# Rescheduling of the first unit's output-weight loads and centring, and of the first output tile of each unit on the Vector engine

A Trainium2 kernel in raw Bass, reviewed for correctness before it was run.

## The reference

~~~python
import numpy as np
import jax
import jax.numpy as jnp
def _softmax(x, axis=-1):
    return jax.nn.softmax(x, axis=axis)
def _gelu(x):
    return jax.nn.gelu(x, approximate=True)
def _silu(x):
    return jax.nn.silu(x)
def _sigmoid(x):
    return jax.nn.sigmoid(x)
def _layernorm(x, axis=-1, eps=1e-05):
    m = jnp.mean(x, axis=axis, keepdims=True)
    v = jnp.var(x, axis=axis, keepdims=True)
    return (x - m) / jnp.sqrt(v + eps)
def _scatter_add(tgt, idx, src, axis=0):
    return tgt.at[idx].add(src)
def _segment_sum(src, seg, n):
    return jax.ops.segment_sum(src, seg, n)
kernel_name = 'mk_sandwich_d1_jaxref_r8_91a45b'
def setup_inputs(seed: int=0):
    np.random.seed(seed)
    _w = jnp.asarray
    def _L0_attn_setup():
        import jax, jax.numpy as jnp
        import numpy as np
        HIDDEN = 512
        NH = 32
        NKV = 8
        HD = 128
        GS = 128
        BASE = 10000.0
        B, S = (2, 256)
        def _dequant(codes, scales):
            w = codes.astype(jnp.float32) - 8.0
            return w * jnp.repeat(scales, GS, axis=0)
        def _rope(x):
            s, d = (x.shape[2], x.shape[3])
            pos = jnp.arange(s, dtype=jnp.float32)
            inv_freq = 1.0 / BASE ** (jnp.arange(0, d, 2, dtype=jnp.float32) / d)
            f = pos[:, None] * inv_freq[None, :]
            cos = jnp.cos(f)[None, None]
            sin = jnp.sin(f)[None, None]
            xe = x[..., ::2]
            xo = x[..., 1::2]
            re = xe * cos - xo * sin
            ro = xo * cos + xe * sin
            return jnp.stack([re, ro], axis=-1).reshape(x.shape)
        key = jax.random.key(seed)
        ks = jax.random.split(key, 9)
        def codes(k, i, o):
            return jax.random.randint(k, (i, o), 0, 16, dtype=jnp.int32)
        def scales(k, i, o):
            return jax.random.uniform(k, (i // GS, o), dtype=jnp.float32) * 0.02
        return {'hidden_states': jax.random.normal(ks[0], (B, S, HIDDEN), jnp.float32), 'q_codes': codes(ks[1], HIDDEN, NH * HD), 'q_scales': scales(ks[2], HIDDEN, NH * HD), 'k_codes': codes(ks[3], HIDDEN, NKV * HD), 'k_scales': scales(ks[4], HIDDEN, NKV * HD), 'v_codes': codes(ks[5], HIDDEN, NKV * HD), 'v_scales': scales(ks[6], HIDDEN, NKV * HD), 'o_codes': codes(ks[7], NH * HD, HIDDEN), 'o_scales': scales(ks[8], NH * HD, HIDDEN)}
    _L0_attn_in = _L0_attn_setup()
    def _L0_ffn_setup():
        import jax, jax.numpy as jnp
        import numpy as np
        D_MODEL = 512
        D_FF = 1376
        def _dequant_linear(x, w_int, scale):
            return jnp.einsum('bsd,fd->bsf', x, w_int.astype(x.dtype)) * scale
        key = jax.random.key(seed)
        ks = jax.random.split(key, 7)
        x = jax.random.normal(ks[0], (2, 256, D_MODEL), dtype=jnp.float32)
        gate_w = jax.random.randint(ks[1], (D_FF, D_MODEL), -127, 127, dtype=jnp.int32)
        up_w = jax.random.randint(ks[2], (D_FF, D_MODEL), -127, 127, dtype=jnp.int32)
        down_w = jax.random.randint(ks[3], (D_MODEL, D_FF), -127, 127, dtype=jnp.int32)
        gate_s = jax.random.uniform(ks[4], (D_FF,), dtype=jnp.float32) * 0.01 + 0.001
        up_s = jax.random.uniform(ks[5], (D_FF,), dtype=jnp.float32) * 0.01 + 0.001
        down_s = jax.random.uniform(ks[6], (D_MODEL,), dtype=jnp.float32) * 0.01 + 0.001
        return {'x': x, 'gate_w': gate_w, 'gate_s': gate_s, 'up_w': up_w, 'up_s': up_s, 'down_w': down_w, 'down_s': down_s}
    _L0_ffn_in = _L0_ffn_setup()
    _d = {'L0_attn_hidden_states': _L0_attn_in['hidden_states'], 'L0_attn_q_codes': _L0_attn_in['q_codes'], 'L0_attn_q_scales': _L0_attn_in['q_scales'], 'L0_attn_k_codes': _L0_attn_in['k_codes'], 'L0_attn_k_scales': _L0_attn_in['k_scales'], 'L0_attn_v_codes': _L0_attn_in['v_codes'], 'L0_attn_v_scales': _L0_attn_in['v_scales'], 'L0_attn_o_codes': _L0_attn_in['o_codes'], 'L0_attn_o_scales': _L0_attn_in['o_scales'], 'L0_ffn_gate_w': _L0_ffn_in['gate_w'], 'L0_ffn_gate_s': _L0_ffn_in['gate_s'], 'L0_ffn_up_w': _L0_ffn_in['up_w'], 'L0_ffn_up_s': _L0_ffn_in['up_s'], 'L0_ffn_down_w': _L0_ffn_in['down_w'], 'L0_ffn_down_s': _L0_ffn_in['down_s']}
    _x0 = _d['L0_attn_hidden_states']
    _d['L0_attn_hidden_states'] = jax.random.normal(jax.random.fold_in(jax.random.key(seed), 1), (4, 512, 512), dtype=_x0.dtype)
    del _x0
    return _d
def reference(L0_attn_hidden_states, L0_attn_q_codes, L0_attn_q_scales, L0_attn_k_codes, L0_attn_k_scales, L0_attn_v_codes, L0_attn_v_scales, L0_attn_o_codes, L0_attn_o_scales, L0_ffn_gate_w, L0_ffn_gate_s, L0_ffn_up_w, L0_ffn_up_s, L0_ffn_down_w, L0_ffn_down_s):
    def _L0_attn_ref(hidden_states, q_codes, q_scales, k_codes, k_scales, v_codes, v_scales, o_codes, o_scales):
        import jax, jax.numpy as jnp
        import numpy as np
        HIDDEN = 512
        NH = 32
        NKV = 8
        HD = 128
        GS = 128
        BASE = 10000.0
        B, S = (2, 256)
        def _dequant(codes, scales):
            w = codes.astype(jnp.float32) - 8.0
            return w * jnp.repeat(scales, GS, axis=0)
        def _rope(x):
            s, d = (x.shape[2], x.shape[3])
            pos = jnp.arange(s, dtype=jnp.float32)
            inv_freq = 1.0 / BASE ** (jnp.arange(0, d, 2, dtype=jnp.float32) / d)
            f = pos[:, None] * inv_freq[None, :]
            cos = jnp.cos(f)[None, None]
            sin = jnp.sin(f)[None, None]
            xe = x[..., ::2]
            xo = x[..., 1::2]
            re = xe * cos - xo * sin
            ro = xo * cos + xe * sin
            return jnp.stack([re, ro], axis=-1).reshape(x.shape)
        b, s, _ = hidden_states.shape
        q = hidden_states @ _dequant(q_codes, q_scales)
        k = hidden_states @ _dequant(k_codes, k_scales)
        v = hidden_states @ _dequant(v_codes, v_scales)
        q = q.reshape(b, s, NH, HD).transpose(0, 2, 1, 3)
        k = k.reshape(b, s, NKV, HD).transpose(0, 2, 1, 3)
        v = v.reshape(b, s, NKV, HD).transpose(0, 2, 1, 3)
        q = _rope(q)
        k = _rope(k)
        rf = NH // NKV
        k = jnp.repeat(k, rf, axis=1)
        v = jnp.repeat(v, rf, axis=1)
        scale = HD ** (-0.5)
        causal = jnp.tril(jnp.ones((s, s), dtype=bool))
        mask = jnp.where(causal, 0.0, -jnp.inf).astype(q.dtype)
        scores = jnp.einsum('bhqd,bhkd->bhqk', q, k) * scale + mask[None, None]
        attn = jax.nn.softmax(scores, axis=-1)
        out = jnp.einsum('bhqk,bhkd->bhqd', attn, v)
        out = out.transpose(0, 2, 1, 3).reshape(b, s, NH * HD)
        return out @ _dequant(o_codes, o_scales)
    def _L0_ffn_ref(x, gate_w, gate_s, up_w, up_s, down_w, down_s):
        import jax, jax.numpy as jnp
        import numpy as np
        D_MODEL = 512
        D_FF = 1376
        def _dequant_linear(x, w_int, scale):
            return jnp.einsum('bsd,fd->bsf', x, w_int.astype(x.dtype)) * scale
        gate = jax.nn.silu(_dequant_linear(x, gate_w, gate_s))
        up = _dequant_linear(x, up_w, up_s)
        h = gate * up
        return _dequant_linear(h, down_w, down_s)
    x = L0_attn_hidden_states
    x = x + _layernorm(_L0_attn_ref(_layernorm(x, axis=-1), L0_attn_q_codes, L0_attn_q_scales, L0_attn_k_codes, L0_attn_k_scales, L0_attn_v_codes, L0_attn_v_scales, L0_attn_o_codes, L0_attn_o_scales), axis=-1)
    x = x + _layernorm(_L0_ffn_ref(_layernorm(x, axis=-1), L0_ffn_gate_w, L0_ffn_gate_s, L0_ffn_up_w, L0_ffn_up_s, L0_ffn_down_w, L0_ffn_down_s), axis=-1)
    return x
_drawn_inputs = setup_inputs
def setup_inputs(seed=0):
    import zlib
    import numpy as np
    out = dict(_drawn_inputs(seed))
    spreads = {}
    factors = {}
    for name, (base, spread) in spreads.items():
        noise = np.random.default_rng([zlib.crc32(name.encode()), seed]).standard_normal(out[name].shape)
        drawn = base * np.exp(spread * noise) if base else spread * noise
        out[name] = jnp.asarray(drawn.astype(out[name].dtype))
    for name, factor in factors.items():
        out[name] = (out[name] * factor).astype(out[name].dtype)
    return out
~~~

## The kernel before

This version passed the check below.

Parts that the change does not touch are left out, as marked.

~~~python
import math
from contextlib import ExitStack
import concourse.bass as bass
from concourse import mybir
F32 = mybir.dt.float32
F16 = mybir.dt.float16
I32 = mybir.dt.int32
BF16 = mybir.dt.bfloat16
ALU = mybir.AluOpType
ACT = mybir.ActivationFunctionType
AX = mybir.AxisListType.X
P = 128
NB, S, D = 4, 512, 512
NH, NKV, HD = 32, 8, 128
GS = 128
HG = NH // NKV
KT = D // P
TT = S // P
NT = NB * TT
UNITS = NKV * NB
QW, KW = HG * HD, HD
GW = QW + 2 * KW
DFF = 1376
FT = -(-DFF // P)
FLAST = DFF - (FT - 1) * P
CHUNKS = GW // P
CROWS = NKV * CHUNKS
EXACT = 0
TINY = 1e-30
EPS = 1e-5
X_UP = 16.0
W_UP = 1024.0
P_UP = 4096.0
O_UP = 16.0
H_DOWN = 1.0 / 16.0
QK_UP = 16.0
SCORE_SCALE = float(HD) ** -0.5 / (QK_UP * QK_UP)
MASKED = 2.0 ** 30
NO_MINIMUM = 3.0e38
EXP_UP = math.log(P_UP)
GROUPS = ((3,), (2,), (1, 0))
ORDER = (3, 2, 1, 0)
NG = len(GROUPS)
DONE = (1, 2, 4)
S_AT = {3: (0, 0), 2: (1, 0), 1: (2, 0), 0: (2, 256)}
P_AT = {3: 0, 2: 512, 1: 896, 0: 1152}
PW = 1280
BLOCKS = PW // P
RING = 4
FULL = (("K", "Q0"), ("Q1",), ("Q2", "V"), ("Q3",))
LAST = (("Y0",), ("Y1",), ("Y2", "X0"), ("Y3", "X1"))
START = ("K", "Q0", "Q1", "Q2", "V", "Q3")
ROPED = tuple(piece for piece in START if piece != "V")
# ... lines 54 to 57 left out
ENTRIES = len(sequence(FULL))
# ... lines 59 to 75 left out
ROPE_BUF = {"K": 0, "Q0": 1, "Q1": 2, "Q2": 0, "Q3": 2}
BUF_USERS = {buf: tuple(piece for piece in ROPED if ROPE_BUF[piece] == buf) for buf in range(3)}
# ... lines 78 to 90 left out
def layer(nc, x, w_codes, w_scales, o_codes, o_scales,
# ... lines 92 to 94 left out
    with ctx:
        def sem(name):
            return ctx.enter_context(nc.semaphore(name))
        def psum(name, shape):
            return ctx.enter_context(nc.psum_tensor(name, shape, F32))
        def sb(name, shape, dt, where=ctx):
            return where.enter_context(nc.sbuf_tensor(name, shape, dt))
# ... lines 102 to 261 left out
        def _(sp):
# ... lines 263 to 274 left out
                             ).then_inc(w_in[buf], 16)
            def load_w(n, buf):
                if n < KT + 2:
                    after(sp, w_prod, n - 1)
                else:
                    sp.wait_ge(w_lod, n - 1)
                sp.sem_inc(sp_passed)
                load_code(n, buf)
                load_scale(n, buf)
            def load_o(m):
                after(sp, o_cent, m)
                sp.sem_inc(sp_passed)
                H = m & (NH - 1)
                sp.dma_start(o_code[:, :], o_codes[bass.ds(H * P, P), :]).then_inc(o_in, 16)
            def swap_halves(V, vpar, piece):
                buf = ROPE_BUF[piece]
                after(sp, rot_sum, buffer_before(V, piece))
                sp.sem_inc(sp_passed)
                sp.wait_ge(other_done, rope_index(V, piece) + 1)
                sp.sem_inc(sp_passed)
                sp.dma_start(swap[0:64, buf, :], other[64:128, buf, :]).then_inc(swap_in[buf], 16)
                sp.dma_start(swap[64:128, buf, :], other[0:64, buf, :]).then_inc(swap_in[buf], 16)
            def turn_p_hi(n, hp):
                after(sp, oq_ps, n - 1)
                sp.sem_inc(sp_passed)
                sp.wait_ge(p_hid, n + 1)
                sp.sem_inc(sp_passed)
                sp.dma_start_transpose(pt_hi[:, hp, :, :], p_hi[:, :]).then_inc(pt_hi_in, 16)
            def turn_p_lo(n, hp):
                sp.wait_ge(p_lod, n + 1)
                sp.sem_inc(sp_passed)
                sp.dma_start_transpose(pt_lo[:, hp, :, :], p_lo[:, :]).then_inc(pt_lo_in, 16)
            def turn_o(n, hp):
                after(sp, o_ps, (n - 1) * KT)
                sp.sem_inc(sp_passed)
                sp.wait_ge(oq_lod, (n + 1) * TT)
                sp.sem_inc(sp_passed)
                sp.dma_start_transpose(ot[:, hp, :, :], flat(o_parts[:, :, :])).then_inc(ot_in, 16)
            sp.dma_start(scale_rows, w_scales.rearrange("k g (c j) -> (g c) k j", j=P)).then_inc(rows_in, 16)
            sp.dma_start(keep[:, :], keep_in).then_inc(rows_in, 16)
            for i in range(TT):
                sp.dma_start(xs[:, i, :], x[0, i * P:(i + 1) * P, :]).then_inc(x0_in[i], 16)
            load_code(0, 0)
            sp.wait_ge(rows_made, 1)
            sp.dma_start(scratch.rearrange("k g (c j) -> (g c) k j", j=P), scale_rows).then_inc(rows_out_dma, 16)
            sp.dma_start(ident[:, :], ident_in).then_inc(const_in, 16)
            load_code(1, 1)
            sp.dma_start(col_raw, head_scales).then_inc(cols_in, 16)
            sp.wait_ge(rows_out_dma, 16)
            load_scale(0, 0)
            load_scale(1, 1)
            load_w(2, 0)
            load_w(3, 1)
            for t, src in ((cos, cos_t), (sin, sin_t)):
                sp.dma_start(t[:, :], src).then_inc(table_in, 16)
            sp.wait_ge(mask_zero, 1)
            sp.dma_start(mask[:, S - P:], mask_in).then_inc(table_in, 16)
            load_x(1)
            load_w(4, 0)
            swap_halves(0, 0, "K")
            swap_halves(0, 0, "Q0")
            load_x(2)
            load_o(0)
            swap_halves(0, 0, "Q1")
            sp.dma_start(wo_scale[:, :, :], o_scales).then_inc(wo_in, 16)
            swap_halves(0, 0, "Q2")
            load_x(3)
            load_w(5, 1)
            for t, src in ((gate_f, gate_s), (up_f, up_s)):
                sp.dma_start(t[:, :], src).then_inc(sc_in, 16)
            def load_res(t):
                after(sp, m_res, t - 1)
                sp.dma_start(xres[:, t % 2, :], x[t // TT, (t % TT) * P:(t % TT + 1) * P, :]).then_inc(res_in[t % 2], 16)
            def unit(U, r, slots=FULL, first=False, more=True, last=False):
                for h in range(HG):
                    n = U * HG + h
                    if first and h == 0:
                        swap_halves(0, 0, "Q3")
                    else:
                        for V, vpar, piece, bank, taken in made_before(U, r, h, slots):
                            if piece != "V":
                                swap_halves(V, vpar, piece)
                    turn_p_hi(n, h % 2)
                    turn_p_lo(n, h % 2)
                    if not (first and h < 2):
                        turn_o(n - 2, h % 2)
                    if first:
                        load_o(h + 1)
                    elif h == 0 and not last:
                        load_o(U + HG)
                    if h == 3 and more:
                        load_w(U + 6, r)
                    if last:
                        if h == 0:
                            sp.wait_ge(rot_sum, len(ROPED) * UNITS)
                        load_res(h)
            unit(0, 0, first=True)
            unit(1, 1)
            for U in range(2, UNITS - 2):
                unit(U, U % 2)
            unit(UNITS - 2, 0, more=False)
            unit(UNITS - 1, 1, slots=LAST, more=False, last=True)
            turn_o(UNITS * HG - 2, 0)
            turn_o(UNITS * HG - 1, 1)
            sp.dma_start(down_f[:, :], down_s.rearrange("(a d) -> a d", a=1).to_broadcast([P, D])).then_inc(sc_in, 16)
            for c in range(NB):
                if c + 1 < NB:
                    for i in range(TT):
                        load_res((c + 1) * TT + i)
                for i in range(TT):
                    t = c * TT + i
                    sp.wait_ge(out_rdy, t + 1)
                    sp.dma_start(out[t // TT, (t % TT) * P:(t % TT + 1) * P, :], z[:, i, :]).then_inc(out_dma[i], 16)
            for i in range(TT):
                sp.wait_ge(out_dma[i], 16 * NB)
        @block.gpsimd
        def _(pool):
            pool.memset(mask[:, 0:S - P], 0.0).then_inc(mask_zero, 1)
            pool.memset(minus_half[:, :], -0.5).then_inc(half_set, 1)
            pool.wait_ge(half_set, 1)
            def rstd_batch(b):
                pool.wait_ge(ln_ve, b + 1)
                pool.tensor_tensor(rstd[:, :], ve[:, :], minus_half[:, :], ALU.pow).then_inc(ln_rstd, 1)
            def rope_add(V, vpar, piece, taken):
                buf = ROPE_BUF[piece]
                pool.wait_ge(piece_dve, taken)
                pool.sem_inc(pool_passed)
                pool.wait_ge(swap_in[buf], swaps_landed(V, piece))
                pool.sem_inc(pool_passed)
                pool.tensor_tensor(rot[:, buf, :], rot[:, buf, :], swap[:, buf, :], ALU.add).then_inc(rot_sum, 1)
            def rope_low(V, vpar, piece):
                buf = ROPE_BUF[piece]
                hi, lo = (k_hi[:, vpar, :], k_lo[:, vpar, :]) if piece == "K" else \
                    (q_hi[:, int(piece[1]), :], q_lo[:, int(piece[1]), :])
                pool.wait_ge(rot_hi, rope_index(V, piece) + 1)
                pool.sem_inc(pool_passed)
                pool.tensor_tensor(lo, rot[:, buf, :], hi, ALU.subtract).then_inc(rot_lo, 1)
            def p_low(n, hp):
                after(pool, pt_lo_in, 16 * n)
                pool.sem_inc(pool_passed)
                pool.wait_ge(p_hid, n + 1)
                pool.sem_inc(pool_passed)
                pool.tensor_tensor(p_lo[:, :], prob[:, hp, :], p_hi[:, :], ALU.subtract).then_inc(p_lod, 1)
            def dequant(n, buf):
                pool.wait_ge(w_in[buf], 32 * ((n >> 1) + 1))
                pool.sem_inc(pool_passed)
                centred = w_code[:, buf, :].bitcast(F32)
                pool.tensor_scalar(centred, w_code[:, buf, :], -8.0, W_UP, ALU.add, ALU.mult).then_inc(w_centred, 1)
                pool.wait_ge(w_centred, n - KT)
                pool.sem_inc(pool_passed)
                pool.tensor_tensor(w_product(n), centred, w_scale[:, buf, :], ALU.mult).then_inc(w_prod, 1)
            def start_rope(piece):
                rope_add(0, 0, piece, START.index(piece) + 1)
            rstd_batch(0)
            for b in range(2):
                pool.memset(y[:, b, :, :], 0.0).then_inc(y_zero, 1)
            rstd_batch(1)
            start_rope("K")
            rope_low(0, 0, "K")
            start_rope("Q0")
            rope_low(0, 0, "Q0")
            start_rope("Q1")
            rope_low(0, 0, "Q1")
            start_rope("Q2")
            rstd_batch(2)
            rope_low(0, 0, "Q2")
            def power(q):
                pool.wait_ge(m_ve, q + 1)
                pool.tensor_tensor(rstd[:, q % 4:q % 4 + 1], ve[:, q % 4:q % 4 + 1], minus_half[:, 0:1],
                                   ALU.pow).then_inc(m_rstd, 1)
# ... lines 445 to 490 left out
        def _(act):
            def w_high(n, up=1.0):
                act.wait_ge(w_prod, n + 1)
                act.activation(flat(w_hi[:, bass.ds(n & (2 * KT - 1), 1), :]), w_product(n), ACT.Copy,
                               scale=up).then_inc(w_hid, 1)
            def o_centre(m):
                act.wait_ge(o_in, 16 * (m + 1))
                act.activation(flat(wo[:, bass.ds(m & (2 * HG - 1), 1), :]), o_code[:, :], ACT.Copy,
                               bias=-8.0).then_inc(o_cent, 1)
            def x_high(t, bank):
                act.wait_ge(xt_ps, t + 1)
                act.activation(x_hi[:, :, t * P:(t + 1) * P], bank.rearrange("p (k c) -> p k c", k=KT),
                               ACT.Copy, scale=X_UP).then_inc(xt_hi, 1)
            def xt_high(b):
                for t in range(b * TT, (b + 1) * TT):
                    x_high(t, row_bank[t % 3])
            def rope_high(V, vpar, piece):
                buf = ROPE_BUF[piece]
                if piece == "K":
                    dst = k_hi[:, vpar, :]
                    after(act, s_ps, (V - 1) * HG * NG)
                else:
                    dst = q_hi[:, int(piece[1]), :]
                    after(act, s_ps, ((V - 1) * HG + int(piece[1]) + 1) * NG)
                act.wait_ge(rot_sum, rope_index(V, piece) + 1)
                act.activation(dst, rot[:, buf, :], ACT.Copy).then_inc(rot_hi, 1)
            def v_high(V, vpar, bank, taken):
                act.wait_ge(piece_ps, taken)
                after(act, oq_ps, (V - 1) * HG)
                act.activation(v_hi[:, vpar, :], ps_p[:, bank, :], ACT.Copy,
                               scale=O_UP / (X_UP * W_UP)).then_inc(v_hid, 1)
            def exps(n, hp, g):
                first, count = min(GROUPS[g]), len(GROUPS[g])
                act.wait_ge(low_done, n * TT + DONE[g])
                act.activation(exp_bias[:, hp, first:first + count], low[:, hp, first:first + count], ACT.Copy,
                               bias=EXP_UP).then_inc(bias_done, 1)
                act.wait_ge(bias_done, n * NG + g + 1)
                for i in GROUPS[g]:
                    a, w = P_AT[i], (i + 1) * P
                    act.activation(prob[:, hp, a:a + w], prob[:, hp, a:a + w], ACT.Exp,
                                   bias=exp_bias[:, hp, i:i + 1], scale=-1.0,
                                   accum_out=exp_sum[:, hp, i:i + 1]).then_inc(exp_done, 1)
            def p_high(n, hp):
                after(act, pt_hi_in, 16 * n)
                after(act, p_lod, n)
                act.wait_ge(exp_done, (n + 1) * TT)
                act.activation(p_hi[:, :], prob[:, hp, :], ACT.Copy).then_inc(p_hid, 1)
            def o_norm(n, h):
                act.wait_ge(oq_ps, n + 1)
                act.wait_ge(inv_done, n + 1)
                after(act, ot_in, 16 * n)
                for i in range(TT):
                    act.activation(o_hi[:, i * P:(i + 1) * P], ps_o[:, i * P:(i + 1) * P], ACT.Copy,
                                   scale=inv_sum[:, h, i:i + 1]).then_inc(oq_hid, 1)
            def rows_out(t, bank):
                act.wait_ge(y_ps, t + 1)
                act.activation(rows_of(t), bank.rearrange("p (k c) -> p k c", k=KT), ACT.Copy).then_inc(y_read, 1)
            def xn_high(t, bank):
                act.wait_ge(m_xt, t + 1)
                act.activation(x_hi[:, :, t * P:(t + 1) * P], bank.rearrange("p (k c) -> p k c", k=KT),
                               ACT.Copy, scale=X_UP).then_inc(m_xhi, 1)
            w_high(0, W_UP)
            xt_high(0)
            for n in range(1, KT):
                w_high(n, W_UP)
            xt_high(1)
            rope_high(0, 0, "K")
            act.wait_ge(table_in, 48)
            act.mul(mask[:, S - P:], mask[:, S - P:], -MASKED).then_inc(mask_set, 1)
            rope_high(0, 0, "Q0")
            rope_high(0, 0, "Q1")
            for g in range(NG):
                exps(0, 0, g)
            p_high(0, 0)
            v_high(0, 0, START.index("V") % 2, START.index("V") + 1)
            rope_high(0, 0, "Q2")
            o_centre(0)
            w_high(4, W_UP)
            act.wait_ge(wo_in, 16)
            act.mul(wo_scale[:, :, :], wo_scale[:, :, :], 1.0 / O_UP).then_inc(sc_cv, 1)
            def ffn_scales():
                act.wait_ge(sc_in, 32)
                act.mul(gate_f[:, :], gate_f[:, :], 1.0 / X_UP).then_inc(sc_cv, 1)
                act.mul(up_f[:, :], up_f[:, :], H_DOWN / X_UP).then_inc(sc_cv, 1)
            def unit(U, r, slots, last=False, first=False):
                for h in range(HG):
                    n = U * HG + h
                    if first and h:
                        o_centre(h)
                    if not (first and h < 2):
                        o_norm(n - 2, (h - 2) % HG)
                    if h == 3 and not last:
                        after(act, o_ps, outs_before(U) + 4)
                        o_centre(U + HG)
                    if h == 2 and not last:
                        act.wait_ge(piece_ps, pieces_before(U))
                        w_high(U + 5)
                    more = not (last and h == HG - 1)
                    late_rows = first and h < 2
                    def rows_high(i):
                        x_high((2 + h) * TT + i, ps_p[:, bank_of(0, place(FULL, h, f"O{i}")), :])
                    if more:
                        for g in range(NG):
                            exps(n + 1, (h + 1) % 2, g)
                        if late_rows:
                            for i in range(KT - 1):
                                rows_high(i)
                        p_high(n + 1, (h + 1) % 2)
                    if late_rows:
                        rows_high(3)
                    if first and h == 0:
                        rope_high(0, 0, "Q3")
                    else:
                        for V, vpar, piece, bank, taken in made_before(U, r, h, slots):
                            if piece != "V":
                                rope_high(V, vpar, piece)
                    for V, vpar, piece, bank, taken in made(U, r, h, slots):
                        if piece == "V":
                            v_high(V, vpar, bank, taken)
                    for piece in slots[h]:
                        if piece[0] in "XY":
                            (xn_high if piece[0] == "X" else rows_out)(
                                int(piece[1]), ps_p[:, bank_of(r, place(slots, h, piece)), :])
            unit(0, 0, FULL, first=True)
            unit(1, 1, FULL)
            for U in range(2, UNITS - 2):
                unit(U, U % 2, FULL)
            ffn_scales()
            unit(UNITS - 2, 0, FULL)
            unit(UNITS - 1, 1, LAST, last=True)
            o_norm(UNITS * HG - 2, HG - 2)
            o_norm(UNITS * HG - 1, HG - 1)
            xn_high(TT - 2, ps_p[:, 0, :])
            xn_high(TT - 1, ps_p[:, 1, :])
            act.wait_ge(sc_in, 48)
            act.mul(down_f[:, :], down_f[:, :], 1.0 / H_DOWN).then_inc(sc_cv, 1)
            act.wait_ge(sc_cv, 4)
            def hidden_high(c, f):
                j = c * FT + f
                rows = P if f < FT - 1 else FLAST
                act.wait_ge(hid_done, j + 1)
                after(act, d_ps, c * TT)
                act.activation(h_hi[0:rows, f, :], hid[0:rows, j % 2, :], ACT.Copy).then_inc(h_hid, 1)
            for c in range(NB):
                for f in range(FT):
                    j = c * FT + f
                    rows = P if f < FT - 1 else FLAST
                    if c + 1 < NB and f in (0, 2, 4, 6):
                        rows_out((c + 1) * TT + f // 2, turn_bank[0])
                    if c + 1 < NB and f in (4, 6, 8, 10):
                        xn_high((c + 1) * TT + (f - 4) // 2, turn_bank[1])
                    act.wait_ge(g_ps, j + 1)
                    after(act, hid_done, j - 1)
                    act.activation(silu[0:rows, j % 2, :], gu_bank[2 * (j % 2)][0:rows, :], ACT.Silu,
                                   scale=gate_f[0:rows, f:f + 1]).then_inc(silu_done, 1)
                    if f:
                        hidden_high(c, f - 1)
                hidden_high(c, FT - 1)
        @block.tensor
        def _(pe):
            pe.wait_ge(const_in, 16)
            def turn_x(t, bank):
                rows = x_rows(t)
                pe.wait_ge(ln_done, t + 1)
                for k in range(KT):
                    mm = pe.transpose(bank[:, k * P:(k + 1) * P], rows[:, k * P:(k + 1) * P], ident[:, :])
                mm.then_inc(xt_ps, 1)
            def xt(b):
                for t in range(b * TT, (b + 1) * TT):
                    after(pe, xt_lo, t - 2)
                    turn_x(t, row_bank[t % 3])
            def by_half(weights):
                return weights.rearrange("p (g k) w -> p g k w", g=2)
            def project(V, batch, piece, bank):
                a = QW if piece == "K" else int(piece[1]) * HD
                half = (V >> 2) & 1
                x0 = batch * S
                for k in range(KT):
                    if isinstance(V, int) and V == 0:
                        pe.wait_ge(w_hid if k == EXACT else w_lod, k + 1)
                    wh, wl = (flat(by_half(part)[:, bass.ds(half, 1), k, a:a + HD]) for part in (w_hi, w_lo))
                    xh, xl = x_hi[:, k, x0:x0 + S], x_lo[:, k, x0:x0 + S]
                    pe.matmul(ps_p[:, bank, :], wh, xh, start=(k == 0), stop=False)
                    mm = pe.matmul(ps_p[:, bank, :], wh, xl, start=False, stop=False)
                    if k != EXACT:
                        mm = pe.matmul(ps_p[:, bank, :], wl, xh, start=False, stop=(k == KT - 1))
                mm.then_inc(piece_ps, 1)
            def project_v(V, batch, bank):
                half = (V >> 2) & 1
                x0 = batch * S
                a = QW + KW
                for k in range(KT):
                    wh, wl = (flat(by_half(part)[:, bass.ds(half, 1), k, a:a + HD]) for part in (w_hi, w_lo))
                    for i in range(TT):
                        o = ps_p[:, bank, i * HD:(i + 1) * HD]
                        xh, xl = (part[:, k, x0 + i * P:x0 + (i + 1) * P] for part in (x_hi, x_lo))
                        pe.matmul(o, xh, wh, start=(k == 0 and i == 0), stop=False)
                        pe.matmul(o, xh, wl, start=False, stop=False)
                        mm = pe.matmul(o, xl, wh, start=False, stop=(k == KT - 1 and i == TT - 1))
                mm.then_inc(piece_ps, 1)
            def output(U, h, hp, nt, bank):
                w = flat(by_half(wo)[:, bass.ds((U >> 2) & 1, 1), h, nt * P:(nt + 1) * P])
# ... lines 693 to 746 left out
            def unit(U, b, slots, last=False, first=False):
# ... lines 748 to 750 left out
                def bank_free(e):
# ... lines 752 to 778 left out
                    else:
                        pe.wait_ge(piece_dve, pieces)
                def out_tile(n, h, nt):
                    e = place(slots, h, f"O{nt}")
                    if first and h < 2:
# ... lines 784 to 799 left out
                for h in range(HG):
# ... lines 801 to 810 left out
                    for nt in range(KT - 1):
                        out_tile(n, h, nt)
                    for piece in slots[h]:
                        e = place(slots, h, piece)
# ... lines 815 to 822 left out
                        else:
# ... lines 824 to 827 left out
                            else:
                                project(U + 1, (b + 1) % NB, piece, bank_of(r, e))
                    out_tile(n, h, 3)
            unit(0, 0, FULL, first=True)
            unit(1, 1, FULL)
# ... lines 833 to 901 left out
        def _(dve):
# ... lines 903 to 963 left out
            def take(V, vpar, piece, bank, taken):
# ... lines 965 to 969 left out
                else:
# ... lines 971 to 975 left out
                    G = (V >> 2) & (NKV - 1)
# ... lines 977 to 1024 left out
            w_low(1, W_UP)
            dequant(3, 1)
            w_low(2, W_UP)
            w_low(3, W_UP)
            exact_factors()
            norm_stats(1)
            start_piece(0)
            norm_rows(1)
            start_piece(1)
            xt_low(1)
            start_piece(2)
            start_piece(3)
            dve.wait_ge(mask_set, 1)
            for g in range(NG):
                lows(0, 0, g)
            norm_stats(2)
            start_piece(4)
            dequant(4, 0)
            norm_rows(2)
            w_low(4, W_UP, exact=True)
            start_piece(5)
            dve.wait_ge(y_zero, 2)
            dve.wait_ge(sc_cv, 1)
            step, asked = [0], [0]
            def link(ins):
                step[0] += 1
                ins.then_inc(m_step, 1)
                dve.wait_ge(m_step, step[0])
            def statistics(source):
                q = asked[0] % 4
                asked[0] += 1
                link(dve.bn_stats(stats[:, q, :], source))
                link(dve.bn_aggr(mv[:, q, :], stats[:, q, :]))
                dve.tensor_scalar(ve[:, q:q + 1], mv[:, q, 1:2], EPS, None, ALU.add).then_inc(m_ve, 1)
            def newest():
                dve.wait_ge(m_rstd, asked[0])
                return (asked[0] - 1) % 4
            def rows_first(t):
                dve.wait_ge(y_read, t + 1)
                statistics(rows_of(t))
            def rows_add(t):
                q = newest()
                link(dve.tensor_scalar(rows_of(t), rows_of(t), mv[:, q, 0:1], rstd[:, q:q + 1],
                                       ALU.subtract, ALU.mult))
                dve.wait_ge(res_in[t % 2], 16 * (t // 2 + 1))
                dve.tensor_tensor(rows_of(t), rows_of(t), xres[:, t % 2, :].rearrange("p (k c) -> p k c", k=KT),
                                  ALU.add).then_inc(m_res, 1)
                dve.wait_ge(m_res, t + 1)
                statistics(rows_of(t))
            def to_xn(t):
                q = newest()
                if t == 0:
                    dve.wait_ge(rot_lo, len(ROPED) * UNITS)
                after(dve, m_xt, t - 1)
                dve.tensor_scalar(xn[:, t % 2, :].rearrange("p (k c) -> p k c", k=KT), rows_of(t), mv[:, q, 0:1],
                                  rstd[:, q:q + 1], ALU.subtract, ALU.mult).then_inc(m_xn, 1)
            def xn_low(t, bank):
                dve.wait_ge(m_xhi, t + 1)
                dve.scalar_tensor_tensor(x_lo[:, :, t * P:(t + 1) * P], bank.rearrange("p (k c) -> p k c", k=KT), X_UP,
                                         x_hi[:, :, t * P:(t + 1) * P], ALU.mult, ALU.subtract).then_inc(m_xlo, 1)
            def add_last(h, nt, bank):
                add_output(UNITS - 1, NB - 1, h, nt, bank, outs_before(UNITS) + (h - 1) * KT + nt)
            def unit(U, b, slots, last=False, first=False):
                r = b % 2
                def out_tile(h, nt):
                    bank = bank_of(r, place(slots, h, f"O{nt}"))
                    before = outs_before(U) + h * KT + nt
                    if h > 2:
                        add_output(U, b, 0, nt, bank, before)
                    elif first and h < 2:
                        x_low((2 + h) * TT + nt, ps_p[:, bank, :])
                    elif not first:
                        add_output(U - 1, (b - 1) % NB, h + 1, nt, bank, before)
                for h in range(HG):
                    n = U * HG + h
                    hp = (h + 1) % 2
                    more = not (last and h == HG - 1)
                    if U == 2 and h == 3:
                        dve.wait_ge(y_zero, NB)
                    if more:
                        for g in range(NG):
                            lows(n + 1, hp, g)
                    if n > 1:
                        o_low(n - 2)
                    for nt in range(KT - 1):
                        out_tile(h, nt)
                    invert(n, h)
                    if first and h == 0:
                        norm_stats(3)
                    if last and h:
                        rows_add(h - 1)
                    for piece in slots[h]:
                        if piece[0] == "X":
                            xn_low(int(piece[1]), ps_p[:, bank_of(r, place(slots, h, piece)), :])
                    for V, vpar, piece, bank, taken in made(U, r, h, slots):
                        if piece != "V":
                            take(V, vpar, piece, bank, taken)
                        if first and piece == "K":
                            norm_rows(3)
                    out_tile(h, 3)
                    for V, vpar, piece, bank, taken in made(U, r, h, slots):
                        if piece == "V":
                            take(V, vpar, piece, bank, taken)
                    if h == 3 and not last:
                        w_low(U + 5, exact=(b + 5) % KT == EXACT)
                    if last and h:
                        to_xn(h - 1)
                    if last:
                        rows_first(h)
            unit(0, 0, FULL, first=True)
            unit(1, 1, FULL)
            for U in range(2, UNITS - 1):
                unit(U, U % NB, FULL)
            unit(UNITS - 1, NB - 1, LAST, last=True)
            def hidden_low(c, f):
                j = c * FT + f
                rows = P if f < FT - 1 else FLAST
                dve.wait_ge(h_hid, j + 1)
                dve.tensor_tensor(h_lo[0:rows, f, :], hid[0:rows, j % 2, :], h_hi[0:rows, f, :],
                                  ALU.subtract).then_inc(h_lod, 1)
            o_low(UNITS * HG - 2)
            rows_add(TT - 1)
            for nt in range(KT):
                add_last(1, nt, nt)
            o_low(UNITS * HG - 1)
            to_xn(TT - 1)
            xn_low(TT - 2, ps_p[:, 0, :])
            xn_low(TT - 1, ps_p[:, 1, :])
            for h in (2, 3):
                for nt in range(KT):
                    add_last(h, nt, (nt + 2) % RING)
            dve.wait_ge(sc_cv, 4)
            def finish(t):
                i = t % TT
                q = newest()
                link(dve.tensor_scalar(z[:, i, :], z[:, i, :], mv[:, q, 0:1], rstd[:, q:q + 1],
                                       ALU.subtract, ALU.mult))
                zi = z[:, i, :].rearrange("p (k c) -> p k c", k=KT)
                dve.tensor_tensor(zi, zi, rows_of(t), ALU.add).then_inc(out_rdy, 1)
            for c in range(NB):
                for f in range(FT):
                    j = c * FT + f
                    rows = P if f < FT - 1 else FLAST
                    if c + 1 < NB and f in (4, 6, 8, 10):
                        xn_low((c + 1) * TT + (f - 4) // 2, turn_bank[1])
                    dve.wait_ge(silu_done, j + 1)
                    dve.wait_ge(u_ps, j + 1)
                    after(dve, h_lod, j - 1)
                    dve.scalar_tensor_tensor(hid[0:rows, j % 2, :], gu_bank[2 * (j % 2) + 1][0:rows, :],
                                             up_f[0:rows, f:f + 1], silu[0:rows, j % 2, :],
                                             ALU.mult, ALU.mult).then_inc(hid_done, 1)
                    if f:
                        hidden_low(c, f - 1)
                    if c + 1 < NB:
                        t = (c + 1) * TT + f // 2
                        if f in (2, 4, 6, 8):
                            to_xn(t - 1)
                        if f in (0, 2, 4, 6):
                            rows_first(t)
                        if f in (1, 3, 5, 7):
                            rows_add(t)
                hidden_low(c, FT - 1)
                for i in range(TT):
                    t = c * TT + i
                    dve.wait_ge(d_ps, t + 1)
                    after(dve, out_dma[i], 16 * c)
                    dve.tensor_tensor(z[:, i, :], ps_p[:, t % 2, :], down_f[:, :], ALU.mult).then_inc(z_done, 1)
# ... lines 1192 to 1214 left out
def kernel(**inputs):
# ... lines 1216 to 1220 left out
    arrays = {
# ... lines 1222 to 1232 left out
        "keep_in": np.tile((np.arange(CHUNKS) < (QW + KW) // P).astype(np.float32), NKV)[:, None],
# ... lines 1234 to 1236 left out
    args = [nc.dram_tensor(k, v.shape, mybir.dt.from_np(v.dtype), kind="ExternalInput").ap() for k, v in arrays.items()]
    out = nc.dram_tensor("out", (NB, S, D), F32, kind="ExternalOutput").ap()
    scratch = nc.dram_tensor("scratch", (KT, NKV, GW), F32, kind="Internal").ap()
# ... lines 1240 to 1242 left out
~~~

## The change

The change takes the output-weight work of the first unit off the critical path. On the ScalarE queue the centring of head `h`'s output weights moves from the start of the slot to after the exponentials, rope and V work. On the SP queue the matching code load `load_o(h)` now stands in slot `h`, ahead of the probability transposes, with `load_o(HG)` kept in the last slot. On the VectorE queue the first output tile of each unit's slot 0 is taken before `o_low`, so its PSUM bank is released sooner.

~~~diff
--- before.py
+++ after.py
@@ -353,14 +353,16 @@
                     else:
                         for V, vpar, piece, bank, taken in made_before(U, r, h, slots):
                             if piece != "V":
                                 swap_halves(V, vpar, piece)
+                    if first and h:
+                        load_o(h)
                     turn_p_hi(n, h % 2)
                     turn_p_lo(n, h % 2)
                     if not (first and h < 2):
                         turn_o(n - 2, h % 2)
-                    if first:
-                        load_o(h + 1)
+                    if first and h == 3:
+                        load_o(HG)
                     elif h == 0 and not last:
                         load_o(U + HG)
                     if h == 3 and more:
                         load_w(U + 6, r)
@@ -574,10 +576,8 @@
                 act.mul(up_f[:, :], up_f[:, :], H_DOWN / X_UP).then_inc(sc_cv, 1)
             def unit(U, r, slots, last=False, first=False):
                 for h in range(HG):
                     n = U * HG + h
-                    if first and h:
-                        o_centre(h)
                     if not (first and h < 2):
                         o_norm(n - 2, (h - 2) % HG)
                     if h == 3 and not last:
                         after(act, o_ps, outs_before(U) + 4)
@@ -606,8 +606,10 @@
                                 rope_high(V, vpar, piece)
                     for V, vpar, piece, bank, taken in made(U, r, h, slots):
                         if piece == "V":
                             v_high(V, vpar, bank, taken)
+                    if first and h:
+                        o_centre(h)
                     for piece in slots[h]:
                         if piece[0] in "XY":
                             (xn_high if piece[0] == "X" else rows_out)(
                                 int(piece[1]), ps_p[:, bank_of(r, place(slots, h, piece)), :])
@@ -1103,11 +1105,13 @@
                         dve.wait_ge(y_zero, NB)
                     if more:
                         for g in range(NG):
                             lows(n + 1, hp, g)
+                    if h == 0:
+                        out_tile(h, 0)
                     if n > 1:
                         o_low(n - 2)
-                    for nt in range(KT - 1):
+                    for nt in range(0 if h else 1, KT - 1):
                         out_tile(h, nt)
                     invert(n, h)
                     if first and h == 0:
                         norm_stats(3)
~~~

## The check

The check is the build for the chip, then a run in the instruction-level simulator with its race detector on. The run must end, and the outputs must be finite and agree with the reference within bounds. The ways it can end:

A. it passes
B. a data race: two accesses to the same memory (SBUF, PSUM or DRAM) that nothing orders, a PSUM bank conflict among them
C. a semaphore race: a wait that different increments can meet, or an increment or clear that is not ordered with a wait and can change what the wait sees
D. deadlock or hang: instructions wait on each other for ever, whether the build finds the cycle, the simulator stops, or the run times out
E. NaN or inf turns up in an output or on the way
F. wrong values: finite, but they differ from the reference by more than the check allows
G. a read of memory that was never written or still holds another tile's data, or an access out of bounds
H. the build refuses the kernel: no space, an operand or instruction that the hardware rules do not allow, or a check of the builder such as low-precision accumulation
I. the chip stops the program with an error

## The review, before the run

**`o_code`, `o_in`, `o_cent` (single-buffered output codes).** SP fills `o_code` in `load_o(m)` after `after(sp, o_cent, m)`, that is, once `m` centrings are complete. ACT reads it in `o_centre(m)` after `act.wait_ge(o_in, 16 * (m + 1))`. Load and centring therefore have to alternate strictly: load 0, centre 0, load 1, centre 1, and so on. Both queues must issue the indices in ascending order.

*SP queue, unit 0.* The old branch was `if first: load_o(h + 1)` with `elif h == 0 and not last: load_o(U + HG)`. The `first` arm shielded the `elif` in every slot of unit 0.

The new guard is `if first and h == 3`, which is false at `h = 0`. The call is `unit(0, 0, first=True)`, so `last` is False and the `elif` is taken: `load_o(0 + 4)`. SP's order is now load 0 (prologue), load 4 (h=0), load 1 (h=1), load 2, load 3, load 4 again.

Load 4 waits for `o_cent >= 4`. At that point only `o_centre(0)` can have run, so `o_cent` is 1. `o_centre(1)` needs `o_in >= 32`, but only load 0 has been issued, so `o_in` is 16. Load 1 sits behind the stalled wait on the same queue. No other code shown increments `o_cent`, so SP cannot move.

*What the others do.* SP issued `turn_p_hi(0)` and `turn_p_lo(0)` before the stall, so ACT can finish `p_high(1)` in slot 0. In slot 1, `p_high(2)` has `after(act, pt_hi_in, 32)`, and `turn_p_hi(1)` is never issued. ACT stops before it reaches `o_centre(1)`, and PE, VectorE and GpSimd then run out of work.

*ACT queue, independently.* `o_centre(h)` now stands at the end of the slot, but `if h == 3 and not last: ... o_centre(U + HG)` is still near the top. In unit 0 the order is centre 0, 1, 2, **4**, 3. Centre 4 waits for `o_in >= 80`. Load 4 needs `o_cent >= 4`, which includes centre 3, later on the same queue. So correcting the SP guard alone would leave `o_cent` at 3 and `o_in` at 64, a second cycle.

**Surplus load.** If the waits did pass, load 4 would be issued twice and every later `o_in` target would be off by 16. This cannot be reached.

**`wo` slots.** Slot `m & 7` is distinct for m = 0..4. PE's first use of these weights comes later than before, and moving a ScalarE write later in its own queue removes no ordering ahead of the stall.

**VectorE move.** For `h == 0`, `out_tile(h, 0)` precedes `o_low(n - 2)`, and the loop starts at 1, so each tile is taken exactly once. In unit 0, slot 0, `n = 0` skips `o_low`, so the order is unchanged. In later units the tile belongs to head 1 of the previous unit while `o_low` handles head 2, so there is no direct data dependence. PE's side is partly hidden, but later units are not reached.

**Races before the stall.** Up to SP's wait in slot 0 the only difference is that load 1 is absent, so fewer accesses are in flight. `swap_halves`, the P transposes and the rope buffers keep their waits. No new unordered pair appears.

**Build, shapes, numerics.** There are no new tiles, operands or dtypes. Arithmetic is unchanged, and nothing new is read unwritten. The prologue's `load_o(0)` and `o_centre(0)` are intact.

**Least trusted place:** the `elif h == 0 and not last: load_o(U + HG)` arm on SP, now open to unit 0, followed by `o_centre(U + HG)` ahead of `o_centre(3)` on ACT.

Chances: A 1%, B 1%, C 1%, D 95%, E 0%, F 1%, G 0.5%, H 0.5%, I 0%.

Forecast: D

## The result

The version deadlocked.

~~~text
DeadlockException: Deadlock detected!
simulate(): machine quiescent with 41 timeline(s) still parked — deadlock:
  core 0 I-130: parked on SemWait { wait: SyncWait { sync_type: semaphore, id: 148, ant_name: Some("o_cent"), wait_mode: sem_ge_imm, wait_value: Some(4), wait_reg: None }, receive_overhead_ns: 0 }
  core 0 I-22553: parked on SemWait { wait: SyncWait { sync_type: semaphore, id: 142, ant_name: Some("xt_hi"), wait_mode: sem_ge_imm, wait_value: Some(16), wait_reg: None }, receive_overhead_ns: 7 }
  core 0 I-22555: parked on DeviceAcquire { device: Engine { engine: DVE, component: WAIT_STAGE }, role: OTHER, parts: DeviceParts { mask: 65535, mode: 0 } }
  core 0 I-3072: parked on SemWait { wait: SyncWait { sync_type: semaphore, id: 153, ant_name: Some("swap_in0"), wait_mode: sem_ge_imm, wait_value: Some(96), wait_reg: None }, receive_overhead_ns: 8 }
  core 0 I-5368: parked on SemWait { wait: SyncWait { sync_type: semaphore, id: 166, ant_name: Some("pt_hi_in"), wait_mode: sem_ge_imm, wait_value: Some(32), wait_reg: None }, receive_overhead_ns: 4 }
  core 0 I-9814: parked on DeviceAcquire { device: Engine { engine: PE, component: WAIT_STAGE }, role: OTHER, parts: DeviceParts { mask: 65535, mode: 0 } }
  core 0 I-9814: parked on SemWait { wait: SyncWait { sync_type: semaphore, id: 143, ant_name: Some("xt_lo"), wait_mode: sem_ge_imm, wait_value: Some(16), wait_reg: None }, receive_overhead_ns: 29 }
  core 0 I-9815: parked on DeviceAcquire { device: Engine { engine: PE, component: WAIT_STAGE }, role: OTHER, parts: DeviceParts { mask: 65535, mode: 0 } }
  core 0 I-9816: parked on DeviceAcquire { device: Engine { engine: PE, component: WAIT_STAGE }, role: OTHER, parts: DeviceParts { mask: 65535, mode: 0 } }
  core 0 I-9817: parked on DeviceAcquire { device: Engine { engine: PE, component: WAIT_STAGE }, role: OTHER, parts: DeviceParts { mask: 65535, mode: 0 } }
  core 0 I-9818: parked on DeviceAcquire { device: Engine { engine: PE, component: WAIT_STAGE }, role: OTHER, parts: DeviceParts { mask: 65535, mode: 0 } }
  core 0 I-9819: parked on DeviceAcquire { device: Engine { engine: PE, component: WAIT_STAGE }, role: OTHER, parts: DeviceParts { mask: 65535, mode: 0 } }
  core 0 I-9820: parked on DeviceAcquire { device: Engine { engine: PE, component: WAIT_STAGE }, role: OTHER, parts: DeviceParts { mask: 65535, mode: 0 } }
  core 0 I-9821: parked on DeviceAcquire { device: Engine { engine: PE, component: WAIT_STAGE }, role: OTHER, parts: DeviceParts { mask: 65535, mode: 0 } }
  core 0 I-9826:
~~~

## The repair

A later version passed the same check. Against the failing version:

~~~diff
--- before.py
+++ after.py
@@ -354,21 +354,21 @@
                         for V, vpar, piece, bank, taken in made_before(U, r, h, slots):
                             if piece != "V":
                                 swap_halves(V, vpar, piece)
                     if first and h:
                         load_o(h)
                     turn_p_hi(n, h % 2)
                     turn_p_lo(n, h % 2)
                     if not (first and h < 2):
                         turn_o(n - 2, h % 2)
-                    if first and h == 3:
-                        load_o(HG)
-                    elif h == 0 and not last:
+                    if U == 1 and h < 2:
+                        load_o(HG + h)
+                    elif U > 1 and h == 0 and not last:
                         load_o(U + HG)
                     if h == 3 and more:
                         load_w(U + 6, r)
                     if last:
                         if h == 0:
                             sp.wait_ge(rot_sum, len(ROPED) * UNITS)
                         load_res(h)
             unit(0, 0, first=True)
             unit(1, 1)
@@ -573,19 +573,19 @@
             def ffn_scales():
                 act.wait_ge(sc_in, 32)
                 act.mul(gate_f[:, :], gate_f[:, :], 1.0 / X_UP).then_inc(sc_cv, 1)
                 act.mul(up_f[:, :], up_f[:, :], H_DOWN / X_UP).then_inc(sc_cv, 1)
             def unit(U, r, slots, last=False, first=False):
                 for h in range(HG):
                     n = U * HG + h
                     if not (first and h < 2):
                         o_norm(n - 2, (h - 2) % HG)
-                    if h == 3 and not last:
+                    if h == 3 and not last and not first:
                         after(act, o_ps, outs_before(U) + 4)
                         o_centre(U + HG)
                     if h == 2 and not last:
                         act.wait_ge(piece_ps, pieces_before(U))
                         w_high(U + 5)
                     more = not (last and h == HG - 1)
                     late_rows = first and h < 2
                     def rows_high(i):
                         x_high((2 + h) * TT + i, ps_p[:, bank_of(0, place(FULL, h, f"O{i}")), :])
@@ -603,18 +603,20 @@
                     else:
                         for V, vpar, piece, bank, taken in made_before(U, r, h, slots):
                             if piece != "V":
                                 rope_high(V, vpar, piece)
                     for V, vpar, piece, bank, taken in made(U, r, h, slots):
                         if piece == "V":
                             v_high(V, vpar, bank, taken)
                     if first and h:
                         o_centre(h)
+                    if U == 1 and h == 0:
+                        o_centre(HG)
                     for piece in slots[h]:
                         if piece[0] in "XY":
                             (xn_high if piece[0] == "X" else rows_out)(
                                 int(piece[1]), ps_p[:, bank_of(r, place(slots, h, piece)), :])
             unit(0, 0, FULL, first=True)
             unit(1, 1, FULL)
             for U in range(2, UNITS - 2):
                 unit(U, U % 2, FULL)
             ffn_scales()
~~~

## Which parts matter

Each of these was run through the same check:

- only the part of the repair at lines 363 to 365 (from `if first and h == 3:`) of the failing version: deadlocked, as before
- only the part of the repair at lines 582 to 582 (from `if h == 3 and not last:`) of the failing version: deadlocked, as before
- only the part of the repair at lines 612 to 612 (from `for piece in slots[h]:`) of the failing version: deadlocked, as before
- the repair without its part at lines 363 to 365 (from `if first and h == 3:`) of the failing version: deadlocked, as before
- the repair without its part at lines 582 to 582 (from `if h == 3 and not last:`) of the failing version: deadlocked, as before
- the repair without its part at lines 612 to 612 (from `for piece in slots[h]:`) of the failing version: deadlocked, as before

## Why

The code buffer `o_code` holds one load at a time. Two waits force strict alternation: `after(sp, o_cent, m)` holds load `m`, and `act.wait_ge(o_in, 16 * (m + 1))` holds centring `m`. The tool printed `o_cent` with `wait_value: Some(4)`, which fits `after` waiting for `m` centrings, although its definition is among the lines left out.

In the old SP code, `if first: load_o(h + 1)` took every trip of unit 0, so the `elif` below it was never tested there. The change narrowed the guard to `if first and h == 3:`. In unit 0, trip h = 0, the guard is false, and `elif h == 0 and not last:` is true. SP therefore issues `load_o(4)` straight after load 0.

The relevant code order is:
- SP: `load_o(4)` in trip h = 0, then in trip h = 1 `load_o(1)`, then `turn_p_hi(1, 1)`.
- ACT: `o_centre(0)` in the prologue, then in trip h = 1 `p_high(2, 0)`, then `rows_high(3)`, and at the end of the trip `o_centre(1)`.

SP waits for `o_cent` 4 while only one centring can have run. ACT in trip h = 1 waits in `p_high(2, 0)` for `pt_hi_in` 32. Only `turn_p_hi(0, 0)` has been issued, so the count stays at 16; the next transpose is behind SP's wait. `o_centre(1)` would also need `o_in` 32, and load 1 is behind the same wait. Each queue waits on work that lies later in the other.

The printed waits fit:
- `o_cent` 4 and `pt_hi_in` 32 are the two sides of the cycle.
- `xt_hi` 16 is row tile (2 + 1) * 4 + 3 = 15, that is `rows_high(3)` of ACT's trip h = 1, just behind the stalled `p_high`.
- `xt_lo` 16 on PE follows from that one.
- `swap_in0` 96 is a third pair of swaps in buffer 0, which fits K of unit 1, behind the stalled wait on SP. The helper that places it is left out.

A second cycle lay behind the first. The change moved `o_centre(h)` to the end of the trip, but `o_centre(U + HG)` stayed near the top of trip h = 3. ACT's order through unit 0 became 0, 1, 2, 4, 3. With loads in ascending order, centring 4 waits for `o_in` 80 at 64, and load 4 waits for `o_cent` 4 at 3.

All three parts of the repair are needed; each one alone, and the repair without any one, deadlocked:
- The SP guard, `if U == 1 and h < 2:` with `elif U > 1 and h == 0 and not last:`, removes load 4 from trip 0. It gives loads 4 and 5 in unit 1, then one per unit. Without it the first cycle stands.
- `and not first` takes centring 4 out from ahead of centring 3. Without it the second cycle stands.
- `if U == 1 and h == 0:` with `o_centre(HG)` puts centring 4 back. Without it load 5 waits for `o_cent` 5 and the count stops at 4.

Together they give both queues 0, 1, 2, 3, 4, 5 and so on, up to 34 at U = 30, so this is a cure. Centring 4 needs no `o_ps` wait: slot `4 & 7` of `wo` has no earlier user.

The early `load_o(h)`, the late `o_centre(h)` and the VectorE move of `out_tile(h, 0)` all stay in the passing version, so none of them had to be undone.

The messages of the partial runs are not printed. Where they stopped is worked out from the code only.

## On a chip

Yes: the same in-order queues and semaphore counts form the cycle on a chip, so the kernel would never finish. This rests on the code, and on the Trainium skill's "Debugging Trainium Hangs", which lists an unsatisfiable set of semaphore waits as a cause of hangs and describes how such a run ends in an execution timeout.

## The review in hindsight

The review was right in letter and cause. The deciding step was to evaluate the rewritten `if`/`elif` at `first`, h = 0: "The `first` arm shielded the `elif` in every slot of unit 0." It then listed SP's loads as 0, 4, 1, 2, 3, 4 and counted `o_cent` at 1 against 4. It also named ACT's stop in `p_high(2)` at `pt_hi_in` 32, which the tool printed.

Its second finding, that centring 4 now precedes centring 3 and that the SP guard alone would not help, follows from the code, and the run with only the SP part, which deadlocked, agrees with it.

One flaw is real. Under "`wo` slots" it says "PE's first use of these weights comes later than before". The change touches no PE line, and PE's waits on these weights are left out, so nothing shown supports that. The place was safe to set aside for the stall, because the slots 0 to 4 are distinct, but PE's use was not shown to move.

## What to carry to other kernels

When the condition of an `if` with an `elif` is narrowed, evaluate every trip the old arm used to absorb, since each may now fall through to the next arm. For a single buffer guarded by a pair of counters whose wait targets come from the index, write out the index order on both queues over the first iterations; they must match and ascend without a gap. When one call is moved within a trip, check the other calls of the same helper in that trip: here moving one past another made a second cycle, and curing both took three edits on two queues.
